# A change to a kernel

A Trainium2 kernel in Tile for eight cores. Each change is traced through the code before it is run; then its result is given, and at the end why.

## The reference

~~~python
import numpy as np
import jax
import jax.numpy as jnp
def _softmax(x, axis=-1):
    return jax.nn.softmax(x, axis=axis)
def _gelu(x):
    return jax.nn.gelu(x, approximate=True)
def _silu(x):
    return jax.nn.silu(x)
def _sigmoid(x):
    return jax.nn.sigmoid(x)
def _layernorm(x, axis=-1, eps=1e-5):
    m = jnp.mean(x, axis=axis, keepdims=True)
    v = jnp.var(x, axis=axis, keepdims=True)
    return (x - m) / jnp.sqrt(v + eps)
def _scatter_add(tgt, idx, src, axis=0):
    return tgt.at[idx].add(src)
def _segment_sum(src, seg, n):
    return jax.ops.segment_sum(src, seg, n)
kernel_name = 'mk_adj_preln_d1_adj_512_c73bf2'
def setup_float32(seed: int = 0):
    np.random.seed(seed)
    _w = jnp.asarray
    def _rec_inputs():
        import jax
        import jax.numpy as jnp
        _gk = jax.random.key(0)
        x = -0.0002928 + 1 * jax.random.normal(jax.random.fold_in(_gk, 1), (16, 1024, 512), jnp.float32)
        _w = (1.0 + jnp.arange(1024, dtype=jnp.float32)) ** -0.5
        _w = _w / _w.mean()
        _pij = jnp.clip(0.0078125 * _w[:, None] * _w[None, :], 0.0, 1.0)
        _a = jax.random.uniform(jax.random.fold_in(_gk, 2), (1024, 1024)) < _pij
        _a = jnp.logical_or(_a, jnp.eye(1024, dtype=bool))
        _af = _a.astype(jnp.float32)
        adj = _af
        return x, adj
    x, adj = _rec_inputs()
    def _L0_gnn_setup():
        import jax, jax.numpy as jnp
        import numpy as np
        B, N, D = (4, 2048, 512)
        H, HD = (8, 64)
        key = jax.random.key(0)
        ks = jax.random.split(key, 6)
        x = jax.random.normal(ks[0], (B, N, D), dtype=jnp.float32)
        adj = (jax.random.uniform(ks[1], (N, N)) < 0.1).astype(jnp.float32)
        adj = jnp.maximum(adj, jnp.eye(N, dtype=jnp.float32))
        s = 0.02
        Wq = jax.random.normal(ks[2], (D, H * HD), dtype=jnp.float32) * s
        Wk = jax.random.normal(ks[3], (D, H * HD), dtype=jnp.float32) * s
        Wv = jax.random.normal(ks[4], (D, H * HD), dtype=jnp.float32) * s
        bq = jnp.zeros((H * HD,), dtype=jnp.float32)
        bk = jnp.zeros((H * HD,), dtype=jnp.float32)
        bv = jnp.zeros((H * HD,), dtype=jnp.float32)
        return {'x': x, 'adj': adj, 'Wq': Wq, 'bq': bq, 'Wk': Wk, 'bk': bk, 'Wv': Wv, 'bv': bv}
    _L0_gnn_all = _L0_gnn_setup()
    _L0_gnn_in = {k: v for k, v in _L0_gnn_all.items() if k in ('Wq', 'bq', 'Wk', 'bk', 'Wv', 'bv', )}
    del _L0_gnn_all
    return {
        "x": x,
        "adj": adj,
        "L0_gnn_Wq": _L0_gnn_in["Wq"],
        "L0_gnn_bq": _L0_gnn_in["bq"],
        "L0_gnn_Wk": _L0_gnn_in["Wk"],
        "L0_gnn_bk": _L0_gnn_in["bk"],
        "L0_gnn_Wv": _L0_gnn_in["Wv"],
        "L0_gnn_bv": _L0_gnn_in["bv"],
    }
def reference_float32(x, adj, L0_gnn_Wq, L0_gnn_bq, L0_gnn_Wk, L0_gnn_bk, L0_gnn_Wv, L0_gnn_bv):
    import jax
    import jax.numpy as jnp
    def _L0_gnn_ref(x, adj, Wq, bq, Wk, bk, Wv, bv):
        import jax, jax.numpy as jnp
        import numpy as np
        B, N, D = (4, 2048, 512)
        H, HD = (8, 64)
        b, n, _ = x.shape
        q = (x @ Wq + bq).reshape(b, n, H, HD)
        k = (x @ Wk + bk).reshape(b, n, H, HD)
        v = (x @ Wv + bv).reshape(b, n, H, HD)
        scores = jnp.einsum('bihd,bjhd->bhij', q, k) / jnp.sqrt(jnp.float32(HD))
        mask = jnp.where(adj == 0, jnp.float32(-1000000000.0), jnp.float32(0.0))
        scores = scores + mask[None, None, :, :]
        weights = jax.nn.softmax(scores, axis=-1)
        out = jnp.einsum('bhij,bjhd->bihd', weights, v)
        return out.reshape(b, n, H * HD)
    h = jnp.maximum(_layernorm(x, axis=-1), 0.0)
    x = x + _L0_gnn_ref(h, adj, L0_gnn_Wq, L0_gnn_bq, L0_gnn_Wk, L0_gnn_bk, L0_gnn_Wv, L0_gnn_bv)
    return x
_drawn_inputs = setup_float32
def setup_float32(seed=0):
    import zlib
    import numpy as np
    out = dict(_drawn_inputs(seed))
    spreads = {'L0_gnn_bq': (0.0, 0.8), 'L0_gnn_bk': (0.0, 0.8), 'L0_gnn_bv': (0.0, 0.1)}
    factors = {'L0_gnn_Wq': 7.476, 'L0_gnn_Wk': 6.99}
    for name, (base, spread) in spreads.items():
        noise = np.random.default_rng([zlib.crc32(name.encode()), seed]).standard_normal(out[name].shape)
        drawn = base * np.exp(spread * noise) if base else spread * noise
        out[name] = jnp.asarray(drawn.astype(out[name].dtype))
    for name, factor in factors.items():
        out[name] = (out[name] * factor).astype(out[name].dtype)
    return out
def setup_inputs():
    return {k: jnp.asarray(v).astype(jnp.bfloat16) for k, v in setup_float32(0).items()}
def reference(**inputs):
    out = reference_float32(**{k: v.astype(jnp.float32) for k, v in inputs.items()})
    return jax.tree.map(lambda v: v.astype(jnp.bfloat16), out)
~~~

## The kernel

This version passes the check below.

~~~python
import concourse.bass as bass
import concourse.tile as tile
from concourse import mybir
from concourse.masks import make_identity
from concourse.libnrt import PhysicalAddress, get_dma_mask_from_physical, logical_to_physical_core_id
ACT = mybir.ActivationFunctionType
ALU = mybir.AluOpType
BF = mybir.dt.bfloat16
F32 = mybir.dt.float32
ET = mybir.EngineType
def input_shard_spec():
    return {}
def kernel(tc, ins, outs):
    nc = tc.nc
    x, adj = ins["x"], ins["adj"]
    wq, wk, wv = ins["L0_gnn_Wq"], ins["L0_gnn_Wk"], ins["L0_gnn_Wv"]
    bq, bk, bv = ins["L0_gnn_bq"], ins["L0_gnn_bk"], ins["L0_gnn_bv"]
    out = outs[0]
    with (
        tc.sbuf_pool(name="const", bufs=1) as cp,
        tc.sbuf_pool(name="work", bufs=1) as wp,
        tc.psum_pool(name="ps", bufs=1) as pp,
    ):
        xs = cp.tile([128, 16, 512], BF, name="xs")
        pid = nc.partition_id()
        xv = x.rearrange("b (t p) d -> p (b t) d", p=128)[:, bass.ds(pid * 16, 16), :]
        wq_s = cp.tile([128, 4, 512], BF, name="wq_s")
        wk_s = cp.tile([128, 4, 512], BF, name="wk_s")
        wv_s = cp.tile([128, 4, 512], BF, name="wv_s")
        adj_s = cp.tile([128, 8, 1024], BF, name="adj_s")
        bqk = cp.tile([128, 2, 4], BF, name="bqk")
        bv_s = cp.tile([128, 512], BF, name="bv_s")
        for t in range(4):
            nc.sync.dma_start(out=xs[:, t, :], in_=xv[:, t, :])
        nc.scalar.dma_start(out=wq_s[:], in_=wq.rearrange("(k p) n -> p k n", p=128))
        nc.scalar.dma_start(out=wk_s[:], in_=wk.rearrange("(k p) n -> p k n", p=128))
        for t in range(4, 8):
            nc.sync.dma_start(out=xs[:, t, :], in_=xv[:, t, :])
        with nc.allow_non_contiguous_dma("bias"):
            nc.gpsimd.dma_start(out=bqk[:, 0, :], in_=bq.rearrange("(h p) -> p h", p=128))
            nc.gpsimd.dma_start(out=bqk[:, 1, :], in_=bk.rearrange("(h p) -> p h", p=128))
        nc.gpsimd.dma_start(out=bv_s[:], in_=bv.rearrange("(o n) -> o n", o=1).broadcast_to([128, 512]))
        adj_v = adj.rearrange("(t p) k -> p t k", p=128)
        for t in range(4):
            nc.sync.dma_start(out=adj_s[:, 2 * t : 2 * t + 2, :], in_=adj_v[:, 2 * t : 2 * t + 2, :])
        nc.sync.dma_start(out=wv_s[:], in_=wv.rearrange("(k p) n -> p k n", p=128))
        for t in range(8, 16, 2):
            nc.sync.dma_start(out=xs[:, t : t + 2, :], in_=xv[:, t : t + 2, :])
        ident = cp.tile([128, 128], BF, name="ident")
        make_identity(nc, ident[:])
        neghalf = cp.tile([128, 4], F32, name="neghalf")
        nc.gpsimd.memset(neghalf[:], -0.5)
        bqk32 = cp.tile([128, 2, 4], F32, name="bqk32")
        nc.gpsimd.tensor_copy(bqk32[:], bqk[:])
        hT = [cp.tile([128, 4, 1024], BF, name=f"hT{b}") for b in range(2)]
        QT = [cp.tile([128, 4, 1024], BF, name=f"QT{b}") for b in range(2)]
        KT = [cp.tile([128, 4, 1024], BF, name=f"KT{b}") for b in range(2)]
        V = [cp.tile([128, 8, 8, 65], BF, name=f"V{b}") for b in range(2)]
        maskT = cp.tile([128, 8, 1024], BF, name="maskT")
        rec_all = cp.tile([128, 16, 2, 4], F32, name="rec_all")
        for b in range(2):
            nc.gpsimd.memset(V[b][:, :, :, 64:65], 1.0)
        mv = cp.tile([128, 16, 2], F32, name="mv")
        rstd = cp.tile([128, 16], F32, name="rstd")
        def ln_stats(t0, n):
            for t in range(t0, t0 + n):
                st = wp.tile([128, 6], F32, name="st", bufs=4)
                nc.vector.bn_stats(out=st[:], in_=xs[:, t, :])
                nc.vector.bn_aggr(out=mv[:, t, :], in_=st[:])
            nc.gpsimd.tensor_scalar(
                out=rstd[:, t0 : t0 + n], in0=mv[:, t0 : t0 + n, 1], scalar1=1e-5, scalar2=1.0, op0=ALU.add, op1=ALU.mult
            )
            nc.gpsimd.tensor_tensor(
                out=rstd[:, t0 : t0 + n], in0=rstd[:, t0 : t0 + n], in1=neghalf[:, :n], op=ALU.pow
            )
        def ln_tile(t, use_s=False):
            b, tt = divmod(t, 8)
            hn = wp.tile([128, 512], BF, name="hn", bufs=3)
            nc.vector.tensor_scalar(
                out=hn[:], in0=xs[:, t, :], scalar1=mv[:, t, 0:1], scalar2=rstd[:, t : t + 1],
                op0=ALU.subtract, op1=ALU.mult,
            )
            if use_s:
                ps = pp.tile([128, 4, 128], BF, name="tps", tag="S", bufs=3)
            else:
                ps = pp.tile([128, 4, 128], BF, name="tps", tag="F", bufs=1)
            for d in range(4):
                nc.tensor.transpose(ps[:, d, :], hn[:, d * 128 : (d + 1) * 128], ident[:])
            nc.scalar.activation(hT[b][:, :, tt * 128 : (tt + 1) * 128], ps[:], ACT.Relu)
        def adj_tile(k):
            ps = pp.tile([128, 8, 128], BF, name="tps", tag="S", bufs=3)
            for q in range(8):
                nc.tensor.transpose(ps[:, q, :], adj_s[:, q, k * 128 : (k + 1) * 128], ident[:])
            nc.vector.tensor_scalar(
                out=maskT[:, k, :], in0=ps[:].rearrange("p a b -> p (a b)"), scalar1=0.0, scalar2=None, op0=ALU.not_equal
            )
        flip = [0]
        def f_qk(b, which, hp, half):
            w, dst = (wq_s, QT[b]) if which == 0 else (wk_s, KT[b])
            ps = pp.tile([128, 512], F32, name="fps", tag="F", bufs=1)
            for d in range(4):
                nc.tensor.matmul(
                    ps[:], lhsT=w[:, d, hp * 128 : (hp + 1) * 128], rhs=hT[b][:, d, half * 512 : (half + 1) * 512],
                    start=(d == 0), stop=(d == 3),
                )
            dsl = dst[:, hp, half * 512 : (half + 1) * 512]
            flip[0] ^= 1
            if flip[0]:
                nc.scalar.activation(dsl, ps[:], ACT.Identity, bias=bqk32[:, which, hp : hp + 1])
            else:
                nc.vector.tensor_scalar(
                    out=dsl, in0=ps[:], scalar1=bqk32[:, which, hp : hp + 1], scalar2=None, op0=ALU.add
                )
        def f_v(b, kt):
            ps = pp.tile([128, 512], F32, name="fps", tag="F", bufs=1)
            for d in range(4):
                nc.tensor.matmul(
                    ps[:], lhsT=hT[b][:, d, kt * 128 : (kt + 1) * 128], rhs=wv_s[:, d, :],
                    start=(d == 0), stop=(d == 3),
                )
            nc.vector.tensor_tensor(
                out=V[b][:, kt, :, 0:64], in0=ps[:].rearrange("p (h d) -> p h d", h=8),
                in1=bv_s[:].rearrange("p (h d) -> p h d", h=8), op=ALU.add,
            )
        units = [(b, qh, hp) for b in range(2) for qh in range(2) for hp in range(4)]
        fill = {}
        def add(g, fn, *a):
            fill.setdefault(g, []).append((fn, a))
        for g, fs in enumerate([[0, 1], [2], [3], [4], [5, 6, 7]]):
            for k in fs:
                add(g, f_v, 0, k)
        add(1, f_qk, 0, 0, 1, 0)
        add(2, f_qk, 0, 1, 1, 0)
        add(3, f_qk, 0, 1, 1, 1)
        add(5, f_qk, 0, 0, 2, 0)
        add(6, f_qk, 0, 1, 2, 0)
        add(7, f_qk, 0, 1, 2, 1)
        add(8, f_qk, 0, 0, 3, 0)
        add(9, f_qk, 0, 1, 3, 0)
        add(10, f_qk, 0, 1, 3, 1)
        for hp in range(4):
            add(11 + 4 * hp, f_qk, 0, 0, hp, 1)
        for i, t in enumerate(range(8, 16)):
            add(12 + i + i // 3, ln_tile, t)
        add(24, f_qk, 1, 0, 0, 0)
        add(25, f_qk, 1, 1, 0, 0)
        add(26, f_qk, 1, 1, 0, 1)
        for k in range(4):
            add(27 + k, f_v, 1, k)
        for k in range(4, 8):
            add(27 + k, f_v, 1, k)
        add(32, f_qk, 1, 0, 1, 0)
        add(33, f_qk, 1, 1, 1, 0)
        add(35, f_qk, 1, 1, 1, 1)
        for hp in (2, 3):
            g0 = 36 + 4 * (hp - 2)
            add(g0, f_qk, 1, 0, hp, 0)
            add(g0 + 1, f_qk, 1, 1, hp, 0)
            add(g0 + 2, f_qk, 1, 1, hp, 1)
        for hp in range(4):
            add(44 + 4 * hp, f_qk, 1, 0, hp, 1)
        P = {}
        stage = {}
        tmps = {}
        def s_step(g):
            u, i = divmod(g, 4)
            b, qh, hp = units[u]
            Pt = wp.tile([128, 2, 2, 512], BF, name="P", bufs=9)
            P[(u, i)] = Pt
            for r in range(2):
                kt = 2 * i + r
                ps = pp.tile([128, 2, 512], F32, name="sps", tag="S", bufs=3)
                for j in range(2):
                    nc.tensor.matmul(
                        ps[:, j, :],
                        lhsT=KT[b][64 * j : 64 * j + 64, hp, kt * 128 : (kt + 1) * 128],
                        rhs=QT[b][64 * j : 64 * j + 64, hp, qh * 512 : (qh + 1) * 512],
                        start=True, stop=True,
                    )
                nc.scalar.activation(Pt[:, r, :, :], ps[:], ACT.Exp, scale=0.125)
        def mask_step(g):
            u, i = divmod(g, 4)
            b, qh, hp = units[u]
            Pt = P[(u, i)]
            m = maskT[:, 2 * i : 2 * i + 2, qh * 512 : (qh + 1) * 512]
            mb = m.unsqueeze(2).broadcast_to([128, 2, 2, 512])
            nc.vector.tensor_tensor(out=Pt[:], in0=Pt[:], in1=mb, op=ALU.mult)
        pvt = {}
        def pv_step(g):
            u, i = divmod(g, 4)
            b, qh, hp = units[u]
            j, half = divmod(i, 2)
            if half == 0:
                pvt[u] = pp.tile([128, 4, 65], F32, name="pv", tag="PV", bufs=1)
            pv = pvt[u]
            for kt in range(4 * half, 4 * half + 4):
                Pt = P[(u, kt // 2)]
                for qt in range(4):
                    nc.tensor.matmul(
                        pv[:, qt, :], lhsT=Pt[:, kt % 2, j, qt * 128 : (qt + 1) * 128],
                        rhs=V[b][:, kt, 2 * hp + j, :],
                        start=(kt == 0 and qt == 0), stop=(kt == 7 and qt == 3), skip_group_check=True,
                    )
        def epi_step(g):
            u, i = divmod(g, 4)
            b, qh, hp = units[u]
            j, half = divmod(i, 2)
            if half == 0:
                return
            pv = pvt[u]
            c, hpp = divmod(u, 2)
            if hpp == 0 and j == 0:
                stage[c] = wp.tile([128, 4, 256], BF, name="stg", bufs=2)
            if j == 0:
                tmps[u] = wp.tile([128, 4, 128], BF, name="tmp", bufs=2)
            tmp = tmps[u]
            rec = rec_all[:, u, j, :]
            nc.vector.reciprocal(out=rec, in_=pv[:, :, 64])
            nc.vector.tensor_tensor(
                out=tmp[:, :, 64 * j : 64 * j + 64], in0=pv[:, :, 0:64], in1=rec.unsqueeze(2).broadcast_to([128, 4, 64]), op=ALU.mult
            )
            if j == 1:
                t0 = b * 8 + qh * 4
                nc.vector.tensor_tensor(
                    out=stage[c][:, :, 128 * hpp : 128 * hpp + 128], in0=tmp[:],
                    in1=xs[:, t0 : t0 + 4, hp * 128 : (hp + 1) * 128], op=ALU.add,
                )
                if hpp == 1:
                    send(c)
        outv = out.rearrange("(r b) (t p) d -> p r b t d", b=2, p=128)
        def engines8(ps, pd):
            mask = get_dma_mask_from_physical(ps, pd)
            picked = [e for e in range(16) if mask >> e & 1][-8:]
            return sum(1 << e for e in picked)
        def send(c):
            b, qh, hp = units[2 * c]
            rows = slice(qh * 4, qh * 4 + 4)
            cols = slice(hp * 128, hp * 128 + 256)
            for arm in tc.SwitchCoreId([ET.Pool, ET.SP]):
                rank = arm.logical % 8
                if rank == 0:
                    if c == 0:
                        cc.wait_entry_barrier(synchronizes=[land])
                    nc.sync.dma_start(out=outv[:, 0, b, rows, cols], in_=stage[c][:])
                    cc.wait_inc(cc.sems[c], 56, acquire=[land[c]])
                    for r in range(1, 8):
                        nc.sync.dma_start(
                            out=outv[:, r, b, rows, cols], in_=land[c, r].rearrange("p (t d) -> p t d", t=4)
                        )
                else:
                    dst = logical_to_physical_core_id(arm.logical - rank, arm.node_id_4, trn_type="TRN2")
                    pa = PhysicalAddress.from_phys(dst, node_id=arm.node_id_4)
                    cc.remote_dma(
                        land[c, rank], stage[c][:].rearrange("p t d -> p (t d)"), remote_sem=cc.sems[c],
                        pid=pa.pnc, routing_id=pa.rid, dma_engine_mask=engines8(arm.pa.phys, dst),
                    )
        ln_stats(0, 4)
        for t in range(4):
            ln_tile(t, True)
        f_qk(0, 0, 0, 0)
        f_qk(0, 1, 0, 0)
        ln_stats(4, 4)
        for t in range(4, 8):
            ln_tile(t, True)
        f_qk(0, 1, 0, 1)
        for k in range(8):
            adj_tile(k)
        G = 64
        land = nc.dram_tensor("land", [8, 8, 128, 1024], BF, kind="Internal")[:]
        ctx = tc.collective(replica_groups=[list(range(8))], shared_outs=[land], sems=8)
        cc = ctx.__enter__()
        for g in range(G + 4):
            if g < G:
                s_step(g)
            if g >= 4:
                pv_step(g - 4)
            if g == 8:
                ln_stats(8, 4)
            if g == 10:
                ln_stats(12, 4)
            for fn, a in fill.get(g, []):
                fn(*a)
            if g >= 4:
                epi_step(g - 4)
            if g < G:
                mask_step(g)
        ctx.__exit__(None, None, None)
~~~

## The check

Each version is built for the chip and then run in the instruction-level simulator with its race detector on. The run must end, and the outputs must be finite and agree with the reference within bounds. A version can fail by a data race, a semaphore race, a deadlock, NaN or inf, wrong values, a read of memory that it has not written, or a refusal by the build. The simulator fills memory that was never written with NaN and refuses most reads of bytes that still belong to an earlier tile. Tile gives a tile its slot at its first write; tiles of one tag take their slots in the order in which the code first writes them, while other ready work may be reordered; a deadlock over slots is found when the kernel is built.

## Change 1, to the kernel above

~~~diff
--- before.py
+++ after.py
@@ -16,52 +16,73 @@
     wq, wk, wv = ins["L0_gnn_Wq"], ins["L0_gnn_Wk"], ins["L0_gnn_Wv"]
     bq, bk, bv = ins["L0_gnn_bq"], ins["L0_gnn_bk"], ins["L0_gnn_bv"]
     out = outs[0]
+    units = [(b, qh, hp) for b in range(2) for hp in range(4) for qh in range(2)]
+    pieces = [
+        (3, 0, range(0, 8), 0, 256),
+        (7, 0, range(0, 8), 256, 256),
+        (11, 1, range(0, 8), 0, 256),
+        (12, 1, range(0, 4), 256, 128),
+        (13, 1, range(4, 8), 256, 128),
+        (14, 1, range(0, 4), 384, 128),
+        (15, 1, range(4, 8), 384, 128),
+    ]
+    npieces = len(pieces)
+    place, opens = {}, set()
+    for u, (b, qh, hp) in enumerate(units):
+        for c, (last, pb, ts, c0, cn) in enumerate(pieces):
+            if pb == b and qh * 4 in ts and c0 <= hp * 128 < c0 + cn:
+                if c not in [p[0] for p in place.values()]:
+                    opens.add(u)
+                r0 = qh * 4 - ts[0]
+                place[u] = (c, slice(r0, r0 + 4), slice(hp * 128 - c0, hp * 128 - c0 + 128))
     with (
         tc.sbuf_pool(name="const", bufs=1) as cp,
         tc.sbuf_pool(name="work", bufs=1) as wp,
         tc.psum_pool(name="ps", bufs=1) as pp,
     ):
+        lands = [
+            nc.dram_tensor(f"land{c}", [8, 128, len(ts) * cn], BF, kind="Internal")[:]
+            for c, (_, _, ts, _, cn) in enumerate(pieces)
+        ]
         xs = cp.tile([128, 16, 512], BF, name="xs")
-        pid = nc.partition_id()
-        xv = x.rearrange("b (t p) d -> p (b t) d", p=128)[:, bass.ds(pid * 16, 16), :]
         wq_s = cp.tile([128, 4, 512], BF, name="wq_s")
         wk_s = cp.tile([128, 4, 512], BF, name="wk_s")
         wv_s = cp.tile([128, 4, 512], BF, name="wv_s")
-        adj_s = cp.tile([128, 8, 1024], BF, name="adj_s")
         bqk = cp.tile([128, 2, 4], BF, name="bqk")
         bv_s = cp.tile([128, 512], BF, name="bv_s")
-        for t in range(4):
-            nc.sync.dma_start(out=xs[:, t, :], in_=xv[:, t, :])
-        nc.scalar.dma_start(out=wq_s[:], in_=wq.rearrange("(k p) n -> p k n", p=128))
-        nc.scalar.dma_start(out=wk_s[:], in_=wk.rearrange("(k p) n -> p k n", p=128))
-        for t in range(4, 8):
-            nc.sync.dma_start(out=xs[:, t, :], in_=xv[:, t, :])
-        with nc.allow_non_contiguous_dma("bias"):
-            nc.gpsimd.dma_start(out=bqk[:, 0, :], in_=bq.rearrange("(h p) -> p h", p=128))
-            nc.gpsimd.dma_start(out=bqk[:, 1, :], in_=bk.rearrange("(h p) -> p h", p=128))
-        nc.gpsimd.dma_start(out=bv_s[:], in_=bv.rearrange("(o n) -> o n", o=1).broadcast_to([128, 512]))
-        adj_v = adj.rearrange("(t p) k -> p t k", p=128)
-        for t in range(4):
-            nc.sync.dma_start(out=adj_s[:, 2 * t : 2 * t + 2, :], in_=adj_v[:, 2 * t : 2 * t + 2, :])
-        nc.sync.dma_start(out=wv_s[:], in_=wv.rearrange("(k p) n -> p k n", p=128))
-        for t in range(8, 16, 2):
-            nc.sync.dma_start(out=xs[:, t : t + 2, :], in_=xv[:, t : t + 2, :])
         ident = cp.tile([128, 128], BF, name="ident")
-        make_identity(nc, ident[:])
         neghalf = cp.tile([128, 4], F32, name="neghalf")
-        nc.gpsimd.memset(neghalf[:], -0.5)
         bqk32 = cp.tile([128, 2, 4], F32, name="bqk32")
-        nc.gpsimd.tensor_copy(bqk32[:], bqk[:])
-        hT = [cp.tile([128, 4, 1024], BF, name=f"hT{b}") for b in range(2)]
+        hT = [cp.tile([128, 8, 4, 128], BF, name=f"hT{b}") for b in range(2)]
+        hn1 = cp.tile([128, 8, 512], BF, name="hn1")
         QT = [cp.tile([128, 4, 1024], BF, name=f"QT{b}") for b in range(2)]
         KT = [cp.tile([128, 4, 1024], BF, name=f"KT{b}") for b in range(2)]
         V = [cp.tile([128, 8, 8, 65], BF, name=f"V{b}") for b in range(2)]
         maskT = cp.tile([128, 8, 1024], BF, name="maskT")
         rec_all = cp.tile([128, 16, 2, 4], F32, name="rec_all")
-        for b in range(2):
-            nc.gpsimd.memset(V[b][:, :, :, 64:65], 1.0)
         mv = cp.tile([128, 16, 2], F32, name="mv")
         rstd = cp.tile([128, 16], F32, name="rstd")
+        pid = nc.sync.partition_id()
+        xv = x.rearrange("b (t p) d -> p (b t) d", p=128)[:, bass.ds(pid * 16, 16), :]
+        wqv = wq.rearrange("(k p) n -> p k n", p=128)
+        nc.scalar.dma_start(out=wq_s[:, 0:2, :], in_=wqv[:, 0:2, :])
+        for t in range(4):
+            nc.sync.dma_start(out=xs[:, t, :], in_=xv[:, t, :])
+        nc.scalar.dma_start(out=wq_s[:, 2:4, :], in_=wqv[:, 2:4, :])
+        nc.sync.dma_start(out=wk_s[:], in_=wk.rearrange("(k p) n -> p k n", p=128))
+        nc.sync.dma_start(out=xs[:, 4:6, :], in_=xv[:, 4:6, :])
+        nc.sync.dma_start(out=xs[:, 6:8, :], in_=xv[:, 6:8, :])
+        nc.sync.dma_start_transpose(out=maskT[:, :, 0:512], in_=adj[0:512, :])
+        nc.sync.dma_start(out=wv_s[:], in_=wv.rearrange("(k p) n -> p k n", p=128))
+        nc.sync.dma_start_transpose(out=maskT[:, :, 512:1024], in_=adj[512:1024, :])
+        for t in range(8, 16, 4):
+            nc.sync.dma_start(out=xs[:, t : t + 4, :], in_=xv[:, t : t + 4, :])
+        nc.gpsimd.memset(neghalf[:], -0.5)
+        make_identity(nc, ident[:])
+        with nc.allow_non_contiguous_dma("bias"):
+            nc.gpsimd.dma_start(out=bqk[:, 0, :], in_=bq.rearrange("(h p) -> p h", p=128))
+            nc.gpsimd.dma_start(out=bqk[:, 1, :], in_=bk.rearrange("(h p) -> p h", p=128))
+        nc.gpsimd.dma_start(out=bv_s[:], in_=bv.rearrange("(o n) -> o n", o=1).broadcast_to([128, 512]))
         def ln_stats(t0, n):
             for t in range(t0, t0 + n):
                 st = wp.tile([128, 6], F32, name="st", bufs=4)
@@ -73,103 +94,60 @@
             nc.gpsimd.tensor_tensor(
                 out=rstd[:, t0 : t0 + n], in0=rstd[:, t0 : t0 + n], in1=neghalf[:, :n], op=ALU.pow
             )
-        def ln_tile(t, use_s=False):
-            b, tt = divmod(t, 8)
-            hn = wp.tile([128, 512], BF, name="hn", bufs=3)
+        def psum(tag, shape, dt):
+            return pp.tile(shape, dt, name="f_" + tag, tag=tag, bufs=3 if tag == "S" else 1)
+        def ln_norm(t, hn):
             nc.vector.tensor_scalar(
-                out=hn[:], in0=xs[:, t, :], scalar1=mv[:, t, 0:1], scalar2=rstd[:, t : t + 1],
+                out=hn, in0=xs[:, t, :], scalar1=mv[:, t, 0:1], scalar2=rstd[:, t : t + 1],
                 op0=ALU.subtract, op1=ALU.mult,
             )
-            if use_s:
-                ps = pp.tile([128, 4, 128], BF, name="tps", tag="S", bufs=3)
-            else:
-                ps = pp.tile([128, 4, 128], BF, name="tps", tag="F", bufs=1)
+        def ln_tile(tag, t):
+            hn = wp.tile([128, 512], BF, name="hn", bufs=4)
+            ln_norm(t, hn[:])
+            ps = psum(tag, [128, 4, 128], BF)
             for d in range(4):
                 nc.tensor.transpose(ps[:, d, :], hn[:, d * 128 : (d + 1) * 128], ident[:])
-            nc.scalar.activation(hT[b][:, :, tt * 128 : (tt + 1) * 128], ps[:], ACT.Relu)
-        def adj_tile(k):
-            ps = pp.tile([128, 8, 128], BF, name="tps", tag="S", bufs=3)
-            for q in range(8):
-                nc.tensor.transpose(ps[:, q, :], adj_s[:, q, k * 128 : (k + 1) * 128], ident[:])
-            nc.vector.tensor_scalar(
-                out=maskT[:, k, :], in0=ps[:].rearrange("p a b -> p (a b)"), scalar1=0.0, scalar2=None, op0=ALU.not_equal
-            )
-        flip = [0]
-        def f_qk(b, which, hp, half):
+            nc.scalar.activation(hT[0][:, t, :, :], ps[:], ACT.Relu)
+        def mask_ne(half, k0, n):
+            m = maskT[:, k0 : k0 + n, half * 512 : (half + 1) * 512]
+            nc.vector.tensor_scalar(out=m, in0=m, scalar1=0.0, scalar2=None, op0=ALU.not_equal)
+        def bias_residual(t):
+            nc.gpsimd.tensor_tensor(out=xs[:, t, :], in0=xs[:, t, :], in1=bv_s[:], op=ALU.add)
+        def f_qk(tag, b, which, hp, half, eng=0):
             w, dst = (wq_s, QT[b]) if which == 0 else (wk_s, KT[b])
-            ps = pp.tile([128, 512], F32, name="fps", tag="F", bufs=1)
+            ps = psum(tag, [128, 512], F32)
             for d in range(4):
                 nc.tensor.matmul(
-                    ps[:], lhsT=w[:, d, hp * 128 : (hp + 1) * 128], rhs=hT[b][:, d, half * 512 : (half + 1) * 512],
+                    ps[:], lhsT=w[:, d, hp * 128 : (hp + 1) * 128], rhs=hT[b][:, 4 * half : 4 * half + 4, d, :],
                     start=(d == 0), stop=(d == 3),
                 )
             dsl = dst[:, hp, half * 512 : (half + 1) * 512]
-            flip[0] ^= 1
-            if flip[0]:
+            if eng:
                 nc.scalar.activation(dsl, ps[:], ACT.Identity, bias=bqk32[:, which, hp : hp + 1])
             else:
                 nc.vector.tensor_scalar(
                     out=dsl, in0=ps[:], scalar1=bqk32[:, which, hp : hp + 1], scalar2=None, op0=ALU.add
                 )
-        def f_v(b, kt):
-            ps = pp.tile([128, 512], F32, name="fps", tag="F", bufs=1)
+        def f_v(tag, b, kt, eng=0):
+            ps = psum(tag, [128, 512], F32)
             for d in range(4):
                 nc.tensor.matmul(
-                    ps[:], lhsT=hT[b][:, d, kt * 128 : (kt + 1) * 128], rhs=wv_s[:, d, :],
-                    start=(d == 0), stop=(d == 3),
-                )
-            nc.vector.tensor_tensor(
-                out=V[b][:, kt, :, 0:64], in0=ps[:].rearrange("p (h d) -> p h d", h=8),
-                in1=bv_s[:].rearrange("p (h d) -> p h d", h=8), op=ALU.add,
-            )
-        units = [(b, qh, hp) for b in range(2) for qh in range(2) for hp in range(4)]
-        fill = {}
-        def add(g, fn, *a):
-            fill.setdefault(g, []).append((fn, a))
-        for g, fs in enumerate([[0, 1], [2], [3], [4], [5, 6, 7]]):
-            for k in fs:
-                add(g, f_v, 0, k)
-        add(1, f_qk, 0, 0, 1, 0)
-        add(2, f_qk, 0, 1, 1, 0)
-        add(3, f_qk, 0, 1, 1, 1)
-        add(5, f_qk, 0, 0, 2, 0)
-        add(6, f_qk, 0, 1, 2, 0)
-        add(7, f_qk, 0, 1, 2, 1)
-        add(8, f_qk, 0, 0, 3, 0)
-        add(9, f_qk, 0, 1, 3, 0)
-        add(10, f_qk, 0, 1, 3, 1)
-        for hp in range(4):
-            add(11 + 4 * hp, f_qk, 0, 0, hp, 1)
-        for i, t in enumerate(range(8, 16)):
-            add(12 + i + i // 3, ln_tile, t)
-        add(24, f_qk, 1, 0, 0, 0)
-        add(25, f_qk, 1, 1, 0, 0)
-        add(26, f_qk, 1, 1, 0, 1)
-        for k in range(4):
-            add(27 + k, f_v, 1, k)
-        for k in range(4, 8):
-            add(27 + k, f_v, 1, k)
-        add(32, f_qk, 1, 0, 1, 0)
-        add(33, f_qk, 1, 1, 1, 0)
-        add(35, f_qk, 1, 1, 1, 1)
-        for hp in (2, 3):
-            g0 = 36 + 4 * (hp - 2)
-            add(g0, f_qk, 1, 0, hp, 0)
-            add(g0 + 1, f_qk, 1, 1, hp, 0)
-            add(g0 + 2, f_qk, 1, 1, hp, 1)
-        for hp in range(4):
-            add(44 + 4 * hp, f_qk, 1, 0, hp, 1)
-        P = {}
-        stage = {}
-        tmps = {}
+                    ps[:], lhsT=hT[b][:, kt, d, :], rhs=wv_s[:, d, :], start=(d == 0), stop=(d == 3),
+                )
+            src = ps[:].rearrange("p (h d) -> p h d", h=8)
+            if eng:
+                nc.scalar.activation(V[b][:, kt, :, 0:64], src, ACT.Copy)
+            else:
+                nc.vector.tensor_copy(V[b][:, kt, :, 0:64], src)
+        P, pvt = {}, {}
         def s_step(g):
             u, i = divmod(g, 4)
             b, qh, hp = units[u]
-            Pt = wp.tile([128, 2, 2, 512], BF, name="P", bufs=9)
+            Pt = wp.tile([128, 2, 2, 512], BF, name="P", bufs=11)
             P[(u, i)] = Pt
             for r in range(2):
                 kt = 2 * i + r
-                ps = pp.tile([128, 2, 512], F32, name="sps", tag="S", bufs=3)
+                ps = psum("S", [128, 2, 512], F32)
                 for j in range(2):
                     nc.tensor.matmul(
                         ps[:, j, :],
@@ -178,22 +156,22 @@
                         start=True, stop=True,
                     )
                 nc.scalar.activation(Pt[:, r, :, :], ps[:], ACT.Exp, scale=0.125)
-        def mask_step(g):
+        def mask_step(g, split=False):
             u, i = divmod(g, 4)
             b, qh, hp = units[u]
             Pt = P[(u, i)]
-            m = maskT[:, 2 * i : 2 * i + 2, qh * 512 : (qh + 1) * 512]
-            mb = m.unsqueeze(2).broadcast_to([128, 2, 2, 512])
-            nc.vector.tensor_tensor(out=Pt[:], in0=Pt[:], in1=mb, op=ALU.mult)
-        pvt = {}
-        def pv_step(g):
-            u, i = divmod(g, 4)
+            for r0, n in ((0, 1), (1, 1)) if split else ((0, 2),):
+                m = maskT[:, 2 * i + r0 : 2 * i + r0 + n, qh * 512 : (qh + 1) * 512]
+                nc.vector.tensor_tensor(
+                    out=Pt[:, r0 : r0 + n], in0=Pt[:, r0 : r0 + n],
+                    in1=m.unsqueeze(2).broadcast_to([128, n, 2, 512]), op=ALU.mult,
+                )
+        def pv_mms(u, j, kts, tag):
             b, qh, hp = units[u]
-            j, half = divmod(i, 2)
-            if half == 0:
-                pvt[u] = pp.tile([128, 4, 65], F32, name="pv", tag="PV", bufs=1)
-            pv = pvt[u]
-            for kt in range(4 * half, 4 * half + 4):
+            if 0 in kts:
+                pvt[(u, j)] = psum(tag, [128, 4, 65], F32)
+            pv = pvt[(u, j)]
+            for kt in kts:
                 Pt = P[(u, kt // 2)]
                 for qt in range(4):
                     nc.tensor.matmul(
@@ -201,31 +179,31 @@
                         rhs=V[b][:, kt, 2 * hp + j, :],
                         start=(kt == 0 and qt == 0), stop=(kt == 7 and qt == 3), skip_group_check=True,
                     )
-        def epi_step(g):
-            u, i = divmod(g, 4)
+        tmps, stages = {}, {}
+        def epilogue(u, j):
             b, qh, hp = units[u]
-            j, half = divmod(i, 2)
-            if half == 0:
-                return
-            pv = pvt[u]
-            c, hpp = divmod(u, 2)
-            if hpp == 0 and j == 0:
-                stage[c] = wp.tile([128, 4, 256], BF, name="stg", bufs=2)
+            pv = pvt[(u, j)]
             if j == 0:
                 tmps[u] = wp.tile([128, 4, 128], BF, name="tmp", bufs=2)
             tmp = tmps[u]
             rec = rec_all[:, u, j, :]
             nc.vector.reciprocal(out=rec, in_=pv[:, :, 64])
             nc.vector.tensor_tensor(
-                out=tmp[:, :, 64 * j : 64 * j + 64], in0=pv[:, :, 0:64], in1=rec.unsqueeze(2).broadcast_to([128, 4, 64]), op=ALU.mult
+                out=tmp[:, :, 64 * j : 64 * j + 64], in0=pv[:, :, 0:64],
+                in1=rec.unsqueeze(2).broadcast_to([128, 4, 64]), op=ALU.mult,
             )
             if j == 1:
-                t0 = b * 8 + qh * 4
-                nc.vector.tensor_tensor(
-                    out=stage[c][:, :, 128 * hpp : 128 * hpp + 128], in0=tmp[:],
-                    in1=xs[:, t0 : t0 + 4, hp * 128 : (hp + 1) * 128], op=ALU.add,
-                )
-                if hpp == 1:
+                t0 = qh * 4
+                c, rows, cols = place[u]
+                if u in opens:
+                    _, _, ts, _, cn = pieces[c]
+                    stages[c] = wp.tile([128, len(ts), cn], BF, name=f"stg{cn}", bufs=2)
+                eng = nc.vector if u == 15 else nc.gpsimd
+                eng.tensor_tensor(
+                    out=stages[c][:, rows, cols], in0=tmp[:],
+                    in1=xs[:, b * 8 + t0 : b * 8 + t0 + 4, hp * 128 : (hp + 1) * 128], op=ALU.add,
+                )
+                if u == pieces[c][0]:
                     send(c)
         outv = out.rearrange("(r b) (t p) d -> p r b t d", b=2, p=128)
         def engines8(ps, pd):
@@ -233,55 +211,108 @@
             picked = [e for e in range(16) if mask >> e & 1][-8:]
             return sum(1 << e for e in picked)
         def send(c):
-            b, qh, hp = units[2 * c]
-            rows = slice(qh * 4, qh * 4 + 4)
-            cols = slice(hp * 128, hp * 128 + 256)
+            _, b, ts, c0, cn = pieces[c]
+            n = len(ts)
+            rows, cols = slice(ts[0], ts[-1] + 1), slice(c0, c0 + cn)
             for arm in tc.SwitchCoreId([ET.Pool, ET.SP]):
                 rank = arm.logical % 8
                 if rank == 0:
                     if c == 0:
-                        cc.wait_entry_barrier(synchronizes=[land])
-                    nc.sync.dma_start(out=outv[:, 0, b, rows, cols], in_=stage[c][:])
-                    cc.wait_inc(cc.sems[c], 56, acquire=[land[c]])
+                        cc.wait_entry_barrier(synchronizes=lands)
+                    nc.sync.dma_start(out=outv[:, 0, b, rows, cols], in_=stages[c][:])
+                    cc.wait_inc(cc.sems[c], 56, acquire=[lands[c]])
                     for r in range(1, 8):
                         nc.sync.dma_start(
-                            out=outv[:, r, b, rows, cols], in_=land[c, r].rearrange("p (t d) -> p t d", t=4)
+                            out=outv[:, r, b, rows, cols], in_=lands[c][r].rearrange("p (t d) -> p t d", t=n)
                         )
                 else:
                     dst = logical_to_physical_core_id(arm.logical - rank, arm.node_id_4, trn_type="TRN2")
                     pa = PhysicalAddress.from_phys(dst, node_id=arm.node_id_4)
                     cc.remote_dma(
-                        land[c, rank], stage[c][:].rearrange("p t d -> p (t d)"), remote_sem=cc.sems[c],
+                        lands[c][rank], stages[c][:].rearrange("p t d -> p (t d)"), remote_sem=cc.sems[c],
                         pid=pa.pnc, routing_id=pa.rid, dma_engine_mask=engines8(arm.pa.phys, dst),
                     )
-        ln_stats(0, 4)
-        for t in range(4):
-            ln_tile(t, True)
-        f_qk(0, 0, 0, 0)
-        f_qk(0, 1, 0, 0)
-        ln_stats(4, 4)
-        for t in range(4, 8):
-            ln_tile(t, True)
-        f_qk(0, 1, 0, 1)
-        for k in range(8):
-            adj_tile(k)
+        nc.gpsimd.tensor_copy(bqk32[:], bqk[:])
+        for b in range(2):
+            nc.gpsimd.memset(V[b][:, :, :, 64:65], 1.0)
+        D = 6
         G = 64
-        land = nc.dram_tensor("land", [8, 8, 128, 1024], BF, kind="Internal")[:]
-        ctx = tc.collective(replica_groups=[list(range(8))], shared_outs=[land], sems=8)
-        cc = ctx.__enter__()
-        for g in range(G + 4):
-            if g < G:
-                s_step(g)
-            if g >= 4:
-                pv_step(g - 4)
-            if g == 8:
-                ln_stats(8, 4)
-            if g == 10:
-                ln_stats(12, 4)
-            for fn, a in fill.get(g, []):
-                fn(*a)
-            if g >= 4:
-                epi_step(g - 4)
-            if g < G:
-                mask_step(g)
+        pre = {g: [] for g in range(G + D + 1)}
+        post = {g: [] for g in range(G + D + 1)}
+        def qk(b, which, hp, half):
+            return lambda tag: f_qk(tag, b, which, hp, half, eng=1 - which)
+        def vv(b, kt):
+            return lambda tag: f_v(tag, b, kt)
+        pre[2] = [vv(0, 0)]
+        post[2] = [qk(0, 0, 0, 1)]
+        pre[3], post[3] = [vv(0, 1)], [vv(0, 2)]
+        pre[4], post[4] = [vv(0, 3)], [vv(0, 4)]
+        pre[5], post[5] = [vv(0, 5)], [vv(0, 6)]
+        pre[6], post[6] = [vv(0, 7)], [qk(0, 1, 1, 0)]
+        pre[7] = [qk(0, 0, 1, 0)]
+        queue = [qk(0, 1, 1, 1), qk(0, 0, 1, 1)]
+        for hp in (2, 3):
+            queue += [qk(0, 1, hp, 0), qk(0, 0, hp, 0), qk(0, 1, hp, 1), qk(0, 0, hp, 1)]
+        queue += [qk(1, 1, 0, 0), qk(1, 0, 0, 0), qk(1, 1, 0, 1)] + [vv(1, k) for k in range(4)]
+        queue += [qk(1, 0, 0, 1)] + [vv(1, k) for k in range(4, 8)]
+        queue += [qk(1, 1, 1, 0), qk(1, 0, 1, 0)]
+        n1 = len(queue)
+        for n, f in enumerate(queue):
+            pre[8 + n * 31 // n1].append(f)
+        queue = [qk(1, 1, 1, 1), qk(1, 0, 1, 1)]
+        for hp in (2, 3):
+            queue += [qk(1, 1, hp, 0), qk(1, 0, hp, 0), qk(1, 1, hp, 1), qk(1, 0, hp, 1)]
+        for n, f in enumerate(queue):
+            pre[40 + 2 * n].append(f)
+        with tc.manual_schedule(engines={ET.PE, ET.Activation, ET.DVE}):
+            ln_stats(0, 2)
+            ln_stats(2, 2)
+            for t in range(4):
+                ln_tile("S", t)
+            f_qk("F", 0, 0, 0, 0, eng=1)
+            f_qk("PV", 0, 1, 0, 0, eng=0)
+            ln_stats(4, 2)
+            ln_stats(6, 2)
+            cc = None
+            for g in range(G + D):
+                if g < G:
+                    s_step(g)
+                if g == 0:
+                    ln_tile("F", 4)
+                    ln_tile("PV", 5)
+                if g == 1:
+                    ln_tile("F", 6)
+                    ln_tile("PV", 7)
+                    f_qk("F", 0, 1, 0, 1, eng=0)
+                    mask_ne(0, 0, 8)
+                for n, f in enumerate(pre[g]):
+                    f("F")
+                if 1 <= g <= G:
+                    mask_step(g - 1)
+                if g >= D:
+                    u, i = divmod(g - D, 4)
+                    j, half = divmod(i, 2)
+                    pv_mms(u, j, range(4 * half, 4 * half + 4), "PV")
+                    if half == 1:
+                        epilogue(u, j)
+                for n, f in enumerate(post[g]):
+                    f("PV" if g < D else "F")
+                if g == 2:
+                    for t in range(8):
+                        bias_residual(t)
+                if g == 4:
+                    mask_ne(1, 0, 8)
+                if g in (7, 8, 9, 10):
+                    ln_stats(2 * g - 6, 2)
+                if g in (11, 12):
+                    for t in range(4):
+                        ln_norm(4 * g - 36 + t, hn1[:, 4 * g - 44 + t, :])
+                if g == 12:
+                    h2 = hn1[:].rearrange("p t d -> p (t d)")
+                    nc.vector.tensor_scalar(out=h2, in0=h2, scalar1=0.0, scalar2=None, op0=ALU.max)
+                    nc.sync.dma_start_transpose(out=hT[1][:].rearrange("p t d q -> p (t d) q"), in_=h2)
+                    for t in range(8, 16):
+                        bias_residual(t)
+                    ctx = tc.collective(replica_groups=[list(range(8))], shared_outs=lands, sems=npieces)
+                    cc = ctx.__enter__()
         ctx.__exit__(None, None, None)
~~~

### Trace

1. The hunks, in order.
- `units` becomes (b, hp, qh). `pieces` and `place` replace the fixed two-unit sends, and seven DRAM `lands` replace `land`.
- `adj_s` goes. `hT` becomes [128,8,4,128], and `hn1` is new.
- Loads: `pid` on sync only, `maskT` by two `dma_start_transpose`, weights split.
- `ln_tile`, `f_qk` and `f_v` take a PSUM tag. `bias_residual` adds bv to `xs`, and V loses its bias.
- `P` bufs 9→11; mask one step late; PV six steps late; stages tagged `stg256`/`stg128`.
- `send` is per piece with seven semaphores.
- The main loop is under `manual_schedule` for PE, ACT and DVE; the collective opens at g=12.

2. Pieces. u = 8b + 2hp + qh. Piece 0 takes b=0, hp 0–1, so units 0–3, last 3. Piece 1 takes 4–7 and piece 2 takes 8–11. Pieces 3..6 take units 12, 13, 14, 15 one each (for 13, `range(4,8)` contains qh*4=4 and r0=0). `opens` = {0,4,8,12,13,14,15}. Every unit lands in exactly one piece, and each piece is filled before its `send`. Output columns 0–256, 256–512 for b=0 and 0–256, 256–384, 384–512 for b=1 cover everything.

3. Space. Const: xs 16384, weights 12288, hT 16384, hn1 8192, QT and KT 32768, V 16640, maskT 16384, small tiles near 2 KiB, about 121 KB. Work: P 45056, hn 4096, tmp 2048, stages 8192+2048, about 61.5 KB. The total of about 183 KB sits well below 208 KiB. PSUM: S 3×2 banks, F 1, PV 1, eight in all.

4. Does the transposed mask have the old layout? Old: `maskT[key, k, query]` from `adj_s[:, q, k*128...]`. New: [512 queries, 1024 keys] into [128, 8, 512], read as out[p,k,q] = adj[q, 128k+p], is the same layout. The `hT[1]` transpose has the same form: out[p,(t d),q] = h2[q, 128(t d)+p], hence token 128t+q, feature 128d+p, which is what `hT[b][:, kt, d, :]` expects. The dtype is 2 bytes, the issuer is SP, the destination is SBUF and 128 or 512 rows are multiples of 16, as the Trainium skill's DMA transpose limits demand. The helper's own handling of a 3-D output is not printed. All three are on one issuing stream, so the two-stream corruption cannot arise among them.

5. Mask timing. `mask_ne(0, 0, 8)` stands at g=1 ahead of `mask_step(0)` in that trip. Unit 1 (qh=1) is masked first by `mask_step(4)` at g=5, and `mask_ne(1, 0, 8)` is at g=4. Last: `mask_step(63)` at g=64, allowed by `1 <= g <= G`.

6. Are Q and K written before S reads them?
- g=0,1 need K half 0 and Q half 0: prologue. g=2 needs K half 1: written at g=1 after `ln_tile` 4–7. g=4 needs Q half 1: `post[2]`.
- hp 1 at g=8: K from `post[6]`, Q from `pre[7]`. K half 1 at `pre[8]`, needed at 10; Q half 1 at 8+31//24=9, needed at 12.
- n1=24. hp 2: trips 10, 11, 13, 14 against need 16 onward. hp 3: 15, 17, 18, 19 against 24.
- b=1: K at 20, Q at 22, K half 1 at 23, needed 32; Q half 1 at 29, needed 36. hp 1: 36, 37, needed 40.
- Second queue: K half 1 hp 1 at 40 (needed 42), Q at 42 (needed 44); hp 2 at 44, 46, 48, 50 against 48, 48, 50, 52; hp 3 at 52, 54, 56, 58 against 56, 56, 58, 60.
A fill comes after `s_step` in its own trip, and each number above is strictly smaller than its need.

7. V. Tiles 0..7 of b=0 are done by `pre[6]`; PV reads 0–3 at g=6 after pre, 4–7 at g=7. For b=1 the tiles end at trip 35, and PV of unit 8 begins at g=38. The ones column is set by `nc.gpsimd.memset(V[b][:, :, :, 64:65], 1.0)` before the loop.

8. P slots under fixed order. P(u,0) and P(u,1) are last read at g=4u+8, P(u,2) and P(u,3) at 4u+9. When `s_step(4u+8)` runs, tiles 4u..4u+8 are alive, nine. With 11 slots the tile of index 4u is replaced at 4u+11, after its reader in PE order. PV's furthest tile at trip g is at most index g−4, reached in the odd half of j=0, masked in trip g−3.

9. PSUM tag PV: during g<6 `post` uses PV, and at g=6 `f("PV" if g < D else "F")` switches to F. A `pv` tile is opened at half 0 and closed by its epilogue after half 1, so no other PV tile falls between. Its first matmul has `start` at kt=0, qt=0, clearing the bits over the bank; the other qt columns overwrite, then add, as the Trainium skill's PSUM page describes. Issue order on PE is fixed by the code, so the clear comes first. The S pair writes separate banks for the two row tiles (512 fp32 each).

10. Can the manual order lock? Each PE, ACT or DVE instruction waits only on instructions written earlier in the code, and slot releases also lie earlier (steps 8 and 9). A cycle would need a backward edge, and none is visible; Pool's `rstd` work depends on DVE results before it.

11. Does `bias_residual` corrupt LN? Tiles 0–7 are altered at g=2, after `ln_norm` of 4–7 at g=0,1. Tiles 8–15 are altered at g=12 after both `ln_norm` halves (g=11, 12) and statistics (g=7..10). The residual reads start at g=9 for b=0 and g=41 for b=1. Write-after-read edges are tracked by tile. Weights sum to one, so adding bv later equals adding it to V; the extra bf16 rounding of x+bv is on the scale of the output's own rounding.

12. GpSimd operands: the residual add reads `tmp` and `xs`, `bias_residual` reads `xs` and `bv_s`; all SBUF. PSUM readers are DVE and ACT only. `pid` from `nc.sync` is used by sync DMAs alone. The matmul takes `hT[b][:, 4*half : 4*half+4, d, :]`, 4×128 = 512 elements against a flat [128,512] output; the counts agree, while acceptance of unequal ranks is a builder matter not printed.

13. The collective. It opens at g=12; the first `send` is at u=3, j=1, g=21, so `cc` is set. Seven senders with eight engines each give 56, and each piece has its own semaphore (`sems=npieces`). Source (t d) with `t=n` on the receiver matches. Rank 0 blocks SP only on senders, and senders wait on rank 0 only for the entry barrier. No later SP load feeds compute: the last transpose precedes it at g=12.

14. Transposes beside remote writes can hang the chip. The `hT[1]` transpose is written before `tc.collective`, and its result feeds b=1 work. The remote sends begin nine trips later. The inside of the barrier is not printed. `ctx.__enter__` lies inside `manual_schedule` and the exit outside, so the contexts do not nest; nothing printed forbids it.

15. Stage reuse: `stg128` has four pieces on two slots; piece 5 waits for piece 3's send to finish reading, which needs no later compute.

16. No fault was found. The riskiest new accesses are the SBUF-to-SBUF transpose into `hT[1]`, ordered by Tile after the `ALU.max` on `h2` and before the g=20 reads, and the crossed contexts. The forecast is a pass, with the remaining doubt on builder acceptance.

Verdict before the run: it passes the check (chance of passing: 77 in 100).

### Result

The version passed the check.

## Why change 1 passed

A near version gave wrong values:

~~~text
AssertionError: relative error 2.379271e-02 > 2e-2
assert 0.02379270535280384 < 0.02
~~~

From that version to this one:

~~~diff
--- before.py
+++ after.py
@@ -298,4 +298,7 @@
                 for n, f in enumerate(post[g]):
                     f("PV" if g < D else "F")
+                if g == 2:
+                    for t in range(8):
+                        bias_residual(t)
                 if g == 4:
                     mask_ne(1, 0, 8)
@@ -309,5 +312,5 @@
                     nc.vector.tensor_scalar(out=h2, in0=h2, scalar1=0.0, scalar2=None, op0=ALU.max)
                     nc.sync.dma_start_transpose(out=hT[1][:].rearrange("p t d q -> p (t d) q"), in_=h2)
-                    for t in range(16):
+                    for t in range(8, 16):
                         bias_residual(t)
                     ctx = tc.collective(replica_groups=[list(range(8))], shared_outs=lands, sems=npieces)
~~~

The change takes bv out of V (`nc.vector.tensor_copy(V[b][:, kt, :, 0:64], src)`) and adds it to the residual in `xs`. The rule, from the code, is that `bias_residual(t)` must stand after the last LN read of tile t and before the first epilogue read of it.

For b=0 the window is narrow. `ln_norm` of tiles 4–7 is at g=0 and 1. Unit 0 adds `xs` tiles 0–3 to its stage when j=1, half=1, so at g = 6+3 = 9. The add under `if g == 2:` lies inside that window. For tiles 8–15 the add at g=12 follows the norms at 11 and 12 and precedes unit 8's read at g=41.

The near version added all 16 tiles at g=12. In code order unit 0's read at g=9 came first, so it took `xs` without bv; unit 1 reads at g=13 and was correct. Tile keeps the written order of the read and the write, so there is no race, only finite wrong values.

Unit 0 is one of 16 units per core. With bv's spread of 0.1, the missing part is likely about 0.1·sqrt(1/16) = 0.025 rms, near the reported 0.0238; the exact metric is not printed.

The trace in hindsight. The forecast was right. Step 11 decided it: it places the add for tiles 0–7 at g=2, after the norms at g=0 and 1, and the residual reads at g=9 and g=41; the near version broke the g=9 bound. The last step named the `hT[1]` transpose and the crossed contexts as riskiest instead. Steps 4, 10, 12 and 14 left builder behaviour open (the transpose helper's 3-D output, slot deadlock, unequal matmul ranks, crossed contexts); the pass settles these for the build and simulator. Step 14's question of transposes beside remote writes is not run on a chip, and the barrier's inside is not printed.

To carry over. When a bias is moved from a matmul output into a shared residual tile updated in place, find the trip of the first epilogue that reads each tile and of the last normalisation read, and check that the update is written between them.
